# A change to a kernel

A Trainium2 kernel in Tile. Each change is traced through the code before it is run; then its result is given, and at the end why.

## The inputs

From the reference program:

~~~python
kernel_name = 'mk_recurrent_d2_jaxref_r8_415e50'
~~~

The reference program's inputs, by name, type and shape:

~~~text
L0_attn_x: float32 [8, 512, 128]
L0_attn_Wg: float32 [128, 128]
L0_attn_bg: float32 [128]
L0_attn_Wv: float32 [128, 128]
L0_attn_bv: float32 [128]
L0_attn_Wd: float32 [128, 128]
L0_attn_bd: float32 [128]
L0_ffn_macro_w: float32 [128, 4]
L0_ffn_micro_w: float32 [4, 128, 2]
L0_ffn_gate_w: float32 [8, 128, 256]
L0_ffn_up_w: float32 [8, 128, 256]
L0_ffn_down_w: float32 [8, 256, 128]
L1_attn_Wq: float32 [128, 128]
L1_attn_bq: float32 [128]
L1_attn_Wk: float32 [128, 128]
L1_attn_bk: float32 [128]
L1_attn_Wv: float32 [128, 128]
L1_attn_bv: float32 [128]
L1_attn_Wo: float32 [128, 128]
L1_attn_bo: float32 [128]
L1_ffn_gate_w: float32 [8, 128]
L1_ffn_w1: float32 [8, 128, 128]
L1_ffn_w2: float32 [8, 128, 128]
L1_ffn_w3: float32 [8, 128, 128]
L1_ffn_w1s: float32 [1, 128, 128]
L1_ffn_w2s: float32 [1, 128, 128]
L1_ffn_w3s: float32 [1, 128, 128]
~~~

## The kernel

This version passes the check below.

~~~python
from contextlib import ExitStack
import concourse.bass as bass
import concourse.tile as tile
from concourse import mybir
from concourse.masks import make_identity
from concourse._compat import with_exitstack
F32 = mybir.dt.float32
F32R = mybir.dt.float32r
F16 = mybir.dt.float16
I32 = mybir.dt.int32
AF = mybir.ActivationFunctionType
ALU = mybir.AluOpType
AX = mybir.AxisListType
PSUM = bass.MemoryType.PSUM
DRAM = bass.MemoryType.DRAM
P = 128
B = 8
S = 512
C = S // P
PARTS = ((0, 4), (4, 4))
ALL = 1000
PLAN = (
    ("pA", 4), ("const", 1), ("pA", ALL), ("pB", 4), ("wgu", 1), ("pB", ALL),
    ("f0A", ALL), ("rA", ALL), ("rB", ALL), ("late", ALL),
    ("mA", ALL), (("f0B", "sA"), (2, 3)), ("sA", ALL), ("f0B", ALL), ("mB", ALL), (("f1A", "sB"), (1, 2)),
    ("f1A", ALL), ("sB", ALL), ("f1B", ALL), ("aA", ALL), ("zA", ALL), ("aB", ALL), ("zB", ALL),
)
E0 = 4
E1 = 8
CLIPPED = "tile index compared with clipped cumulative counts, computed on chip"
@with_exitstack
def kernel_body(
    ctx: ExitStack,
    tc: tile.TileContext,
    x: bass.AP,
    wp0: bass.AP,
    wr0: bass.AP,
    wgu: bass.AP,
    wdn: bass.AP,
    wp1: bass.AP,
    wvo: bass.AP,
    wr1: bass.AP,
    w13: bass.AP,
    w2s: bass.AP,
    bcol: bass.AP,
    bo: bass.AP,
    out: bass.AP,
):
    nc = tc.nc
    cst = ctx.enter_context(tc.tile_pool(name="cst", bufs=1))
    per = ctx.enter_context(tc.tile_pool(name="per", bufs=1))
    wk = ctx.enter_context(tc.tile_pool(name="wk", bufs=2))
    sm = ctx.enter_context(tc.tile_pool(name="sm", bufs=1))
    dr = ctx.enter_context(tc.tile_pool(name="dr", bufs=1, space=DRAM))
    ps = ctx.enter_context(tc.tile_pool(name="ps", bufs=1, space=PSUM))
    BANKS = {"f": 4, "m": 2, "a": 2}
    def bank(kind, shape):
        return ps.tile(shape, F32, tag=kind, name="ps_" + kind, bufs=BANKS[kind])
    def ring(shape):
        return wk.tile(shape, F32, tag="ring", name="ring", bufs=9)
    XB = [per.tile([P, C, P], F32, name="x", tag=f"x{b}") for b in range(B)]
    def load_x(b):
        nc.sync.dma_start(out=XB[b], in_=x[b].rearrange("(c p) d -> p c d", p=P))
    def load(src, shape, name):
        t = cst.tile(shape, F32, name=name)
        nc.sync.dma_start(out=t, in_=src)
        return t
    def split(src, cols, name, eng, raw_tile, chunk=512):
        hi = cst.tile([P, cols], F32R, name=name + "h", tag=name + "h")
        lo = cst.tile([P, cols], F32R, name=name + "l", tag=name + "l")
        raws = []
        for c0 in range(0, cols, chunk):
            c1 = min(cols, c0 + chunk)
            raw = raw_tile([P, chunk])
            nc.sync.dma_start(out=raw[:, 0 : c1 - c0], in_=src[:, c0:c1])
            raws.append((c0, c1, raw))
        def parts():
            for c0, c1, raw in raws:
                nc.scalar.copy(hi[:, c0:c1], raw[:, 0 : c1 - c0])
                eng.tensor_tensor(
                    lo[:, c0:c1], raw[:, 0 : c1 - c0], hi[:, c0:c1], ALU.subtract
                )
        return hi, lo, parts
    x1d = dr.tile([B, P, C, P], F32, name="x1d")
    load_x(0)
    load_x(1)
    WR0 = cst.tile([P, P], F32, name="WR0")
    nc.scalar.dma_start(out=WR0, in_=wr0)
    BC = cst.tile([P, 6], F32, name="BC")
    nc.scalar.dma_start(out=BC, in_=bcol)
    load_x(2)
    load_x(3)
    WP0h, WP0l, wp0_parts = split(wp0, 3 * P, "WP0", nc.vector, ring)
    for b in range(4, B):
        load_x(b)
    WGUh, WGUl, wgu_parts = split(wgu, E0 * 1024, "WGU", nc.gpsimd, ring)
    WDN = load(wdn, [P, 2 * E1 * P], "WDN")
    ident = cst.tile([P, P], F32, name="ident")
    make_identity(nc, ident)
    mhalf = cst.tile([P, 16], F32, name="mhalf")
    nc.gpsimd.memset(mhalf, -0.5)
    ii = cst.tile([P, 40], I32, name="ii")
    nc.gpsimd.iota(ii, pattern=[[1, 40]], base=0, channel_multiplier=0)
    lowt = ring([P, P])
    nc.gpsimd.memset(lowt, 1.0)
    nc.gpsimd.affine_select(
        out=lowt, in_=lowt, compare_op=ALU.is_gt, fill=0.0, base=0,
        pattern=[[1, P]], channel_multiplier=-1,
    )
    zero = cst.tile([P, P + 3], F32, name="zero")
    nc.vector.memset(zero, 0.0)
    ones16 = cst.tile([P, P], F16, name="ones16")
    nc.vector.memset(ones16, 1.0)
    ones = cst.tile([P, 8], F32, name="ones")
    nc.vector.memset(ones, 1.0)
    smask = {}
    for E in (E0, E1):
        m = cst.tile([P, E, 16], F32, name=f"smask{E}")
        nc.vector.memset(m, 1.0)
        nc.vector.memset(m[:, :, 0:1], 0.0)
        smask[E] = m
    iof = cst.tile([P, 40], F32, name="iof")
    sli = cst.tile([P, 48], I32, name="sli")
    nc.gpsimd.iota(sli, pattern=[[P, 48]], base=0, channel_multiplier=1)
    slot = cst.tile([P, 48], F32, name="slot")
    ltri = cst.tile([P, P], F16, name="ltri")
    caus = cst.tile([P, P], F32, name="caus")
    pref = cst.tile([P, 8], F32, name="pref")
    hb = cst.tile([P, 2], F32, name="hb")
    def constants():
        nc.vector.tensor_copy(iof, ii)
        nc.vector.tensor_copy(slot, sli)
        nc.vector.tensor_copy(ltri, lowt)
        nc.vector.tensor_tensor(caus, lowt, ident, ALU.add)
        nc.vector.tensor_scalar(pref, iof[:, 0:8], -1.0, 8.0, ALU.mult, ALU.add)
        nc.vector.tensor_scalar(hb, BC[:, 0:2], 0.5, None, ALU.mult)
        wp0_parts()
    def layernorm(src, rows, nt):
        st = sm.tile([P, nt, 6], F32, tag="st", name="st", bufs=4)
        mv = sm.tile([P, nt, 2], F32, tag="mv", name="mv", bufs=4)
        for i in range(nt):
            nc.vector.bn_stats(out=st[:, i, :], in_=src[:, i, :])
        for i in range(nt):
            nc.vector.bn_aggr(out=mv[:, i, :], in_=st[:, i, :])
        ve = sm.tile([P, nt], F32, tag="ve", name="ve", bufs=4)
        nc.vector.tensor_scalar(ve, mv[:, :, 1], 1e-5, None, ALU.add)
        rs = sm.tile([P, nt], F32, tag="rs", name="rs", bufs=4)
        nc.gpsimd.tensor_tensor(rs, ve, mhalf[:, 0:nt], ALU.pow)
        nm = sm.tile([P, nt], F32, tag="nm", name="nm", bufs=4)
        nc.vector.scalar_tensor_tensor(nm, mv[:, :, 0], -1.0, rs, ALU.mult, ALU.mult)
        for i in range(nt):
            nc.scalar.activation(
                rows[:, i, 0:P], src[:, i, :], AF.Identity, bias=nm[:, i : i + 1],
                scale=rs[:, i : i + 1],
            )
    def transposed(rows, fu, kind):
        tp = bank(kind, [P, S])
        for i in range(C):
            nc.tensor.transpose(tp[:, i * P : (i + 1) * P], rows[:, i, 0:P], ident)
        nc.scalar.copy(fu, tp)
        return tp
    def halves(fu):
        hi = wk.tile([P, S], F32R, tag="xh", name="xh", bufs=2)
        lo = wk.tile([P, S], F32R, tag="xl", name="xl", bufs=2)
        nc.scalar.copy(hi, fu)
        nc.vector.tensor_tensor(lo, fu, hi, ALU.subtract)
        return hi, lo
    def gath(shape=(P, C, P)):
        return wk.tile(list(shape), F32, tag="gath", name="gath", bufs=5)
    def mm3(ps, lh, ll, rh, rl):
        nc.tensor.matmul(ps, lh, rh, start=True, stop=False)
        nc.tensor.matmul(ps, lh, rl, start=False, stop=False)
        nc.tensor.matmul(ps, ll, rh, start=False, stop=True)
    def first_max(sc, nt, E, pfx):
        mx = sm.tile([P, nt], F32, tag=pfx + "mx", name="mx")
        nc.vector.tensor_reduce(mx, sc, AX.X, ALU.max)
        eq = sm.tile([P, nt, E], F32, tag="fm" "eq", name="eq")
        nc.vector.tensor_tensor(
            eq, sc, mx[:, :, None].to_broadcast([P, nt, E]), ALU.is_equal
        )
        nc.vector.tensor_tensor(
            eq, eq, pref[:, None, 0:E].to_broadcast([P, nt, E]), ALU.mult
        )
        km = sm.tile([P, nt], F32, tag="fm" "km", name="km")
        nc.vector.tensor_reduce(km, eq, AX.X, ALU.max)
        oh = sm.tile([P, nt, E], F16, tag=pfx + "oh", name="oh")
        nc.vector.tensor_tensor(
            oh, eq, km[:, :, None].to_broadcast([P, nt, E]), ALU.is_equal
        )
        return mx, oh
    def routing(nt, E, ohk, NT, stride, pfx, kind):
        K = len(ohk)
        if K == 1:
            ohs = ohk[0]
        else:
            ohs = sm.tile([P, nt, E], F16, tag="os", name="os")
            nc.vector.tensor_tensor(ohs, ohk[0], ohk[1], ALU.add)
        rp = bank(kind, [P, 2, nt * E])
        flat = ohs.rearrange("p t e -> p (t e)")
        nc.tensor.matmul(rp[:, 1, :], ones16, flat, start=True, stop=True)
        nc.tensor.matmul(rp[:, 0, :], ltri, flat, start=True, stop=True)
        cnt = sm.tile([P, E, nt], F32, tag="cn", name="cn")
        nc.vector.tensor_copy(cnt, rp[:, 1, :].rearrange("p (t e) -> p e t", e=E))
        inc = sm.tile([P, E, nt], F32, tag="in", name="in")
        msk = smask[E] if nt == 16 else None
        nc.vector.tensor_tensor_scan(
            inc.rearrange("p e t -> p (e t)"), msk.rearrange("p e t -> p (e t)"),
            cnt.rearrange("p e t -> p (e t)"), 0.0, ALU.mult, ALU.add,
        )
        ni = sm.tile([P, E], I32, tag="ni", name="ni")
        nc.vector.tensor_scalar(ni, inc[:, :, nt - 1], 127.0, None, ALU.add)
        tl = sm.tile([P, E], I32, tag="tl", name="tl")
        nc.vector.tensor_single_scalar(tl, ni, 7, ALU.arith_shift_right)
        tlf = sm.tile([P, E], F32, tag="tf", name="tf")
        nc.vector.tensor_copy(tlf, tl)
        cs = sm.tile([P, E], F32, tag="cs", name="cs")
        nc.vector.tensor_tensor_scan(cs, ones[:, 0:E], tlf, 0.0, ALU.mult, ALU.add)
        ge = sm.tile([1, NT, E - 1], F32, tag="ge", name="ge")
        nc.vector.tensor_tensor(
            ge, iof[0:1, 0:NT, None].to_broadcast([1, NT, E - 1]),
            cs[0:1, None, 0 : E - 1].to_broadcast([1, NT, E - 1]), ALU.is_ge,
        )
        gs = sm.tile([1, NT], F32, tag="gs", name="gs")
        nc.vector.tensor_reduce(gs, ge, AX.X, ALU.add)
        eo = sm.tile([1, NT], I32, tag=pfx + "eo", name="eo", bufs=2)
        nc.vector.tensor_scalar(eo, gs, float(stride), None, ALU.mult)
        bs = sm.tile([P, E], F32, tag="bs", name="bs")
        nc.vector.tensor_tensor(bs, cs, tlf, ALU.subtract)
        ex = sm.tile([P, E, nt], F32, tag="ex", name="ex")
        nc.vector.tensor_tensor(ex, inc, cnt, ALU.subtract)
        nc.vector.scalar_tensor_tensor(
            ex, bs[:, :, None].to_broadcast([P, E, nt]), 128.0, ex, ALU.mult, ALU.add
        )
        pm = sm.tile([P, nt, E], F32, tag="pm", name="pm")
        nc.vector.tensor_tensor(
            pm, rp[:, 0, :].rearrange("p (t e) -> p t e", e=E),
            ex.rearrange("p e t -> p t e"), ALU.add,
        )
        pf = sm.tile([P, K, nt], F32, tag="pf", name="pf")
        for k in range(K):
            pk = sm.tile([P, nt, E], F32, tag="pk", name="pk")
            nc.vector.tensor_tensor(pk, pm, ohk[k], ALU.mult)
            nc.vector.tensor_reduce(pf[:, k, :], pk, AX.X, ALU.add)
        pi = sm.tile([P, K, nt], I32, tag=pfx + "pi", name="pi", bufs=2)
        nc.vector.tensor_copy(pi, pf)
        hm = sm.tile([P, K, nt], F32, tag=pfx + "hm", name="hm")
        last = nc.vector.scalar_tensor_tensor(
            hm, slot[:, None, 0 : K * nt].rearrange("p o (k t) -> p (o k) t", k=K),
            float(-K * nt * P), pf, ALU.add, ALU.subtract,
        )
        return pi, eo, hm, last.ins
    def fetch(dst, src, row0):
        nc.sync.dma_start(
            out=dst, in_=src[row0 : row0 + S, :].rearrange("(c p) d -> p c d", p=P)
        )
    def sorted_rows(name, NT, width):
        return dr.tile([NT * P, width], F32, name=name)
    def clear(d, width, i0, i1):
        nc.sync.dma_start(
            out=d[i0 * P : i1 * P, :].rearrange("(t p) d -> p t d", p=P),
            in_=zero[:, None, 0:width].to_broadcast([P, i1 - i0, width]),
        )
    def scatter(dst, col, src, group):
        r = nc.gpsimd.indirect_dma_start(
            out=dst, out_offset=bass.IndirectOffsetOnAxis(ap=col, axis=0), in_=src,
            in_offset=None,
        )
        tc.add_to_no_dep_group(group, r.ins)
        tc.declare_no_dep(r.ins, group=group, reason="each row of the table goes to a slot of its own")
    def pipeline(n, stages):
        depth = max(sk for _, sk in stages)
        held = {}
        for step in range(n + depth):
            for fn, sk in stages:
                j = step - sk
                if 0 <= j < n:
                    fn(j, held.setdefault(j, {}))
            held.pop(step - depth, None)
            yield
    def reg_offsets(eo, j, n, hi):
        _, vs = nc.values_load_multi_w_load_instructions(
            eo[0:1, j : j + n], [mybir.EngineType.PE], min_val=0, max_val=hi,
            skip_runtime_bounds_check_because=CLIPPED,
        )
        return vs
    ST = []
    for p_, (b0, nb) in enumerate(PARTS):
        nt = nb * C
        ST.append({
            "dx0": sorted_rows(f"dx0_{p_}", nt + E0 - 1, P + 3),
            "dx1": sorted_rows(f"dx1_{p_}", 2 * nt + E1 - 1, P + 2),
        })
    def pre0(pi_):
        b0, nb = PARTS[pi_]
        nt = nb * C
        s = ST[pi_]
        rows = []
        W01 = sm.tile([P, nt, 2], F32, tag="W01", name="W01")
        er = sm.tile([P, nt, 12], F32, tag="er", name="er")
        if pi_ == 1:
            rows_b = per.tile([P, nb, C, P + 3], F32, tag="V", name="rows_b")
        s["T"] = []
        for b in range(nb):
            if pi_ == 0:
                rb = per.tile([P, C, P + 3], F32, name="rows", tag="rows", bufs=4)
            else:
                rb = rows_b[:, b, :, :]
            rows.append(rb)
            layernorm(XB[b0 + b], rb, C)
            yield
        for b in range(nb):
            bt = slice(b * C, (b + 1) * C)
            fu = per.tile([P, S], F32, name="fu0", tag=f"h{b0 + b}")
            transposed(rows[b], fu, "f")
            s["T"].append(fu)
            rp = bank("f", [P, C, P])
            for i in range(C):
                nc.tensor.matmul(
                    rp[:, i, :], fu[:, i * P : (i + 1) * P], WR0, start=True, stop=True
                )
            nc.scalar.activation(er[:, bt, :], rp[:, :, 0:12], AF.Exp, scale=-1.0)
            yield
        nc.vector.tensor_scalar(er, er, 1.0, None, ALU.add)
        sg = sm.tile([P, nt, E0], F32, tag="sg", name="sg")
        nc.vector.reciprocal(sg, er[:, :, 0:E0])
        mx, oh = first_max(sg, nt, E0, "a")
        NT = nt + E0 - 1
        s["NT0"] = NT
        us = sm.tile([P, nt, 2, E0], F32, tag="us", name="us")
        nc.vector.tensor_tensor(
            us, er[:, :, E0:12].rearrange("p t (g j) -> p t j g", j=2),
            oh[:, :, None, :].to_broadcast([P, nt, 2, E0]), ALU.mult,
        )
        u = sm.tile([P, nt, 2], F32, tag="u", name="u")
        nc.vector.tensor_reduce(u, us, AX.X, ALU.add)
        nc.vector.reciprocal(u, u)
        s["r0"] = routing(nt, E0, [oh], NT, 1024, "a", "f")
        v = sm.tile([P, nt], F32, tag="v", name="v")
        nc.vector.tensor_scalar(v, mx, 1e-9, None, ALU.add)
        nc.vector.reciprocal(v, v)
        nc.vector.tensor_tensor(v, v, mx, ALU.mult)
        d = sm.tile([P, nt], F32, tag="d", name="d")
        nc.vector.tensor_reduce(d, u, AX.X, ALU.add)
        nc.vector.tensor_scalar(d, d, 1e-9, None, ALU.add)
        nc.vector.reciprocal(d, d)
        nc.vector.tensor_tensor(d, d, v, ALU.mult)
        nc.vector.tensor_tensor(
            W01, u, d[:, :, None].to_broadcast([P, nt, 2]), ALU.mult
        )
        posi = s["r0"][0]
        for b in range(nb):
            bt = slice(b * C, (b + 1) * C)
            nc.vector.tensor_copy(rows[b][:, :, P : P + 2], W01[:, bt, :])
            nc.vector.tensor_copy(rows[b][:, :, P + 2], s["r0"][2][:, 0, bt])
        for t in range(nt):
            scatter(s["dx0"], posi[:, 0, t : t + 1], rows[t // C][:, t % C, :], f"s0{pi_}")
            yield
    def recur(pi_):
        b0, nb = PARTS[pi_]
        s = ST[pi_]
        s["s"] = []
        kind = "a"
        for b in range(nb):
            hi, lo = halves(s["T"][b])
            pj = []
            for j in range(3):
                ps = bank(kind, [P, S])
                mm3(ps, WP0h[:, j * P : (j + 1) * P], WP0l[:, j * P : (j + 1) * P], hi, lo)
                t = ring([P, S])
                if j == 2:
                    nc.scalar.activation(t, ps, AF.Tanh, bias=BC[:, 2:3])
                else:
                    nc.scalar.activation(t, ps, AF.Tanh, bias=hb[:, j : j + 1], scale=0.5)
                pj.append(t)
            td, tg, tv = pj
            nc.vector.tensor_scalar(td, td, 0.499, 0.5, ALU.mult, ALU.add)
            nc.vector.scalar_tensor_tensor(tg, tg, 1.0, tv, ALU.add, ALU.mult)
            h = ring([P, S])
            nc.vector.tensor_tensor_scan(h, td, tg, 0.0, ALU.mult, ALU.add)
            sp = bank(kind, [P, C, P])
            for i in range(C):
                nc.tensor.transpose(sp[:, i, :], h[:, i * P : (i + 1) * P], ident)
            st = per.tile([P, C, P], F32, name="st", tag=f"h{b0 + b}")
            nc.scalar.activation(st, sp, AF.Copy, scale=0.5)
            s["s"].append(st)
            yield
    def ffn0(pi_):
        s = ST[pi_]
        NT = s["NT0"]
        eo = s["r0"][1]
        home = PARTS[pi_][1] * S
        dy = dr.tile([home + NT * P, P], F32, name=f"dy0_{pi_}")
        s["dy0"] = dy
        offs = {}
        def load(j, t):
            if j % 8 == 0:
                vs = reg_offsets(eo, j, min(8, NT - j), 1024 * (E0 - 1))
                for i, v in enumerate(vs):
                    offs[j + i] = v
            t["x"] = wk.tile([P, P + 3], F32, tag="xg", name="xg", bufs=6)
            ld = nc.sync.dma_start(out=t["x"], in_=s["dx0"][j * P : (j + 1) * P, :])
            if pi_ == 0:
                with tc.issue_after(ld.ins):
                    next(lates, None)
        def xpose(j, t):
            tp = bank("f", [P, P])
            nc.tensor.transpose(tp, t["x"][:, 0:P], ident)
            t["hi"] = wk.tile([P, P], F32R, tag="gh", name="gh", bufs=3)
            t["lo"] = wk.tile([P, P], F32R, tag="gl", name="gl", bufs=3)
            nc.scalar.copy(t["hi"], tp)
            nc.vector.tensor_tensor(t["lo"], tp, t["hi"], ALU.subtract)
        def gateup(j, t):
            v = offs[j]
            g = bank("f", [P, 512])
            u = bank("f", [P, 512])
            for ps, off in ((g, 0), (u, 512)):
                wh = WGUh[:, bass.ds(v + off, 512)]
                wl = WGUl[:, bass.ds(v + off, 512)]
                nc.tensor.matmul(ps, t["hi"], wh, start=True, stop=False)
                nc.tensor.matmul(ps, t["hi"], wl, start=False, stop=False)
                nc.tensor.matmul(ps, t["lo"], wh, start=False, stop=True)
            h = wk.tile([P, 512], F32, tag="sl", name="sl", bufs=3)
            nc.scalar.activation(h, g, AF.Silu)
            for e in range(2):
                c = slice(e * 256, (e + 1) * 256)
                nc.vector.scalar_tensor_tensor(
                    h[:, c], u[:, c], t["x"][:, P + e : P + e + 1], h[:, c],
                    ALU.mult, ALU.mult,
                )
            t["h"] = h
        def hpose(j, t):
            hp = bank("f", [P, 4, P])
            for i in range(4):
                nc.tensor.transpose(hp[:, i, :], t["h"][:, i * P : (i + 1) * P], ident)
            t["hT"] = wk.tile([P, 4, P], F32, tag="hT", name="hT")
            nc.scalar.copy(t["hT"][:, 0:2, :], hp[:, 0:2, :])
            nc.vector.tensor_copy(t["hT"][:, 2:4, :], hp[:, 2:4, :])
        def down(j, t):
            yp = bank("f", [P, P])
            vd = offs[j] // 2
            for i in range(4):
                nc.tensor.matmul(
                    yp, t["hT"][:, i, :], WDN[:, bass.ds(vd + i * P, P)],
                    start=(i == 0), stop=(i == 3),
                )
            y = wk.tile([P, P], F32, tag="y0", name="y0", bufs=12)
            nc.scalar.copy(y, yp)
            di = sm.tile([P, 1], I32, tag="di", name="di", bufs=4)
            nc.vector.scalar_tensor_tensor(
                di, slot[:, j : j + 1], float(home), t["x"][:, P + 2 : P + 3], ALU.add, ALU.add
            )
            scatter(dy, di, y, f"o0{pi_}")
        yield from pipeline(NT, [(load, 0), (hpose, 4), (xpose, 2), (gateup, 3), (down, 4)])
    def mid(pi_):
        b0, nb = PARTS[pi_]
        nt = nb * C
        s = ST[pi_]
        rows = []
        W01 = sm.tile([P, nt, 2], F32, tag="W01", name="W01")
        LG = sm.tile([P, nt, E1 + 1], F32, tag="LG", name="LG")
        if pi_ == 0:
            fus = per.tile([P, nb, S], F32, tag="fu", name="fu")
            Vs = per.tile([P, nb, C, P + 2], F32, tag="V", name="V")
        else:
            fus = cst.tile([P, nb, S], F32, tag="WGUh", name="fu")
            Vs = cst.tile([P, nb, C, 129], F32, tag="WGUl", name="V")
        s["fu"] = [fus[:, b, :] for b in range(nb)]
        s["V"] = [Vs[:, b, :, 0:129] for b in range(nb)]
        def norm(b):
            xb = XB[b0 + b]
            yg = gath()
            fetch(yg, s["dy0"], b * S)
            nc.scalar.activation(yg, yg, AF.Silu)
            nc.vector.tensor_tensor(yg, s["s"][b], yg, ALU.mult)
            nc.vector.tensor_tensor(xb, xb, yg, ALU.add)
            nc.sync.dma_start(out=x1d[b0 + b], in_=xb)
            rb = per.tile([P, C, P + 2], F32, name="rows", tag="rows", bufs=4)
            rows.append(rb)
            layernorm(xb, rb, C)
        def values(b):
            fu = s["fu"][b]
            V = s["V"][b]
            lp = transposed(rows[b], fu, "m")
            vp = bank("m", [P, C, P])
            for c in range(C):
                x_ = fu[:, c * P : (c + 1) * P]
                nc.tensor.matmul(
                    lp[:, c * E1 : (c + 1) * E1], x_, late["WVR"][:, P : P + E1],
                    start=True, stop=True,
                )
                nc.tensor.matmul(vp[:, c, :], x_, late["WVR"][:, 0:P], start=True, stop=True)
            nc.scalar.copy(
                LG[:, b * C : (b + 1) * C, 0:E1],
                lp[:, 0 : C * E1].rearrange("p (c e) -> p c e", e=E1),
            )
            nc.vector.tensor_tensor(
                V[:, :, 0:P], vp, late["bva"][:, None, :].to_broadcast([P, C, P]), ALU.add
            )
            nc.gpsimd.memset(V[:, :, P : P + 1], 1.0)
        for b in range(nb + 1):
            if b < nb:
                norm(b)
                yield
            if b > 0:
                values(b - 1)
                yield
        m0, oh0 = first_max(LG[:, :, 0:E1], nt, E1, "b")
        L2 = sm.tile([P, nt, E1], F32, tag="L2", name="L2")
        nc.vector.scalar_tensor_tensor(L2, oh0, -3e38, LG[:, :, 0:E1], ALU.mult, ALU.add)
        m1, oh1 = first_max(L2, nt, E1, "c")
        NT = 2 * nt + E1 - 1
        s["NT1"] = NT
        s["r1"] = routing(nt, E1, [oh0, oh1], NT, 384, "b", "m")
        nc.vector.tensor_copy(LG[:, :, E1], m1)
        nc.vector.tensor_tensor(
            LG, LG, m0[:, :, None].to_broadcast([P, nt, E1 + 1]), ALU.subtract
        )
        nc.scalar.activation(LG, LG, AF.Exp)
        m = sm.tile([P, nt], F32, tag="lm", name="lm")
        nc.vector.tensor_reduce(m, LG[:, :, 0:E1], AX.X, ALU.add)
        nc.vector.reciprocal(W01[:, :, 0], m)
        nc.vector.tensor_tensor(W01[:, :, 1], LG[:, :, E1], W01[:, :, 0], ALU.mult)
        s["mid"] = rows, W01
        yield
    def send1(pi_):
        b0, nb = PARTS[pi_]
        s = ST[pi_]
        rows, W01 = s["mid"]
        posi1 = s["r1"][0]
        for b in range(nb):
            bt = slice(b * C, (b + 1) * C)
            r2 = wk.tile([P, C, P + 2], F32, tag="r2", name="r2", bufs=3)
            nc.vector.tensor_copy(r2[:, :, 0:P], rows[b][:, :, 0:P])
            for k, r in enumerate((rows[b], r2)):
                nc.vector.tensor_copy(r[:, :, P], W01[:, bt, k])
                nc.vector.tensor_copy(r[:, :, P + 1], s["r1"][2][:, k, bt])
            for k, r in enumerate((rows[b], r2)):
                for i in range(C):
                    t = b * C + i
                    scatter(s["dx1"], posi1[:, k, t : t + 1], r[:, i, :], f"s1{pi_}")
                    yield
    def attn(pi_):
        b0, nb = PARTS[pi_]
        s = ST[pi_]
        s["at"] = [None] * nb
        s["sh"] = [None] * nb
        def feats(b, t):
            with tc.issue_after(s["r1"][3]):
                t["hi"], t["lo"] = halves(s["fu"][b])
            qk = []
            for j in range(2):
                ps = bank("a", [P, S])
                w = slice(j * P, (j + 1) * P)
                mm3(ps, late["WP1h"][:, w], late["WP1l"][:, w], t["hi"], t["lo"])
                e = ring([P, S])
                nc.scalar.activation(e, ps, AF.Exp, bias=BC[:, 3 + j : 4 + j])
                r = ring([P, S])
                nc.scalar.activation(r, ps, AF.Relu, bias=BC[:, 3 + j : 4 + j])
                nc.vector.scalar_tensor_tensor(r, e, 1.0, r, ALU.min, ALU.add)
                qk.append(r)
            t["q"], t["k"] = qk
        def shared(b, t):
            gp = bank("a", [P, S])
            mm3(gp, late["WP1h"][:, 2 * P : 3 * P], late["WP1l"][:, 2 * P : 3 * P], t["hi"], t["lo"])
            up = bank("a", [P, S])
            mm3(up, late["WP1h"][:, 3 * P : 4 * P], late["WP1l"][:, 3 * P : 4 * P], t["hi"], t["lo"])
            hs = wk.tile([P, S], F32, tag="hs", name="hs", bufs=1)
            nc.scalar.activation(hs, gp, AF.Silu)
            nc.vector.tensor_tensor(hs, up, hs, ALU.mult)
            t["hs"] = hs
        def shared_down(b, t):
            fp = bank("a", [P, C, P])
            for i in range(C):
                nc.tensor.matmul(
                    fp[:, i, :], t["hs"][:, i * P : (i + 1) * P], late["W2S"], start=True, stop=True
                )
            sh = per.tile([P, C, P], F32, name="sh", tag=f"x{b0 + b}")
            nc.scalar.copy(sh, fp)
            s["sh"][b] = sh
        def scores(b, t):
            kp = bank("a", [P, C - 1, P])
            for i in range(C - 1):
                nc.tensor.transpose(kp[:, i, :], t["k"][:, i * P : (i + 1) * P], ident)
            t["kn"] = ring([P, C - 1, P])
            nc.scalar.copy(t["kn"], kp)
            ap_ = bank("a", [P, C, P])
            for i in range(C):
                c = slice(i * P, (i + 1) * P)
                nc.tensor.matmul(ap_[:, i, :], t["k"][:, c], t["q"][:, c], start=True, stop=True)
            t["A"] = ring([P, C, P])
            nc.vector.tensor_tensor(
                t["A"], ap_, caus[:, None, :].to_broadcast([P, C, P]), ALU.mult
            )
        def states(b, t):
            V = s["V"][b]
            kp = bank("a", [P, C - 1, 129])
            t["kv"] = []
            for c in range(C - 1):
                nc.tensor.matmul(kp[:, c, :], t["kn"][:, c, :], V[:, c, :], start=True, stop=True)
            for c in range(C - 1):
                kv = wk.tile([P, 129], F32, tag="kv", name="kv", bufs=4)
                if c == 0:
                    nc.scalar.copy(kv, kp[:, c, :])
                else:
                    nc.vector.tensor_tensor(kv, kp[:, c, :], t["kv"][-1], ALU.add)
                t["kv"].append(kv)
        def outs(b, t):
            V = s["V"][b]
            at = per.tile([P, C, P], F32, name="at", tag=f"h{b0 + b}")
            for i2 in range(C // 2):
                op_ = bank("a", [P, 2, 129])
                for i in range(2):
                    c = 2 * i2 + i
                    nc.tensor.matmul(
                        op_[:, i, :], t["A"][:, c, :], V[:, c, :], start=True, stop=(c == 0)
                    )
                    if c > 0:
                        nc.tensor.matmul(
                            op_[:, i, :], t["q"][:, c * P : (c + 1) * P], t["kv"][c - 1],
                            start=False, stop=True,
                        )
                rd = sm.tile([P, 2], F32, tag="rd", name="rd", bufs=2)
                nc.vector.tensor_scalar(rd, op_[:, :, 128], 1e-6, None, ALU.add)
                nc.vector.reciprocal(rd, rd)
                for i in range(2):
                    nc.vector.scalar_tensor_tensor(
                        at[:, 2 * i2 + i, :], op_[:, i, 0:P], rd[:, i : i + 1], late["BO"],
                        ALU.mult, ALU.add,
                    )
            s["at"][b] = at
        yield from pipeline(
            nb,
            [(scores, 1), (feats, 0), (states, 1), (shared, 0), (outs, 1), (shared_down, 0)],
        )
    def ffn1(pi_):
        s = ST[pi_]
        NT = s["NT1"]
        eo = s["r1"][1]
        home = 2 * PARTS[pi_][1] * S
        dy = dr.tile([home + NT * P, P], F32, name=f"dy1_{pi_}")
        s["dy1"] = dy
        offs = {}
        W = lambda q: min(2, NT - 2 * q)
        def load(q, t):
            j = 2 * q
            if j % 8 == 0:
                vs = reg_offsets(eo, j, min(8, NT - j), 384 * (E1 - 1))
                for i, v in enumerate(vs):
                    offs[j + i] = v
            n = W(q)
            t["x"] = wk.tile([P, 2, P + 2], F32, tag="xg", name="xg", bufs=6)
            nc.sync.dma_start(
                out=t["x"][:, 0:n, :],
                in_=s["dx1"][j * P : (j + n) * P, :].rearrange("(i p) d -> p i d", p=P),
            )
        def xpose(q, t):
            n = W(q)
            tp = bank("f", [P, 2, P])
            for i in range(n):
                nc.tensor.transpose(tp[:, i, :], t["x"][:, i, 0:P], ident)
            t["xT"] = wk.tile([P, 2, P], F32, tag="xt1", name="xt1", bufs=2)
            nc.scalar.copy(t["xT"][:, 0:n, :], tp[:, 0:n, :])
        def gateup(q, t):
            n = W(q)
            gu = bank("f", [P, 2, 256])
            for i in range(n):
                nc.tensor.matmul(
                    gu[:, i, :], t["xT"][:, i, :], late["W13"][:, bass.ds(offs[2 * q + i], 256)],
                    start=True, stop=True,
                )
            h = wk.tile([P, 2, P], F32, tag="sl", name="sl", bufs=3)
            for i in range(n):
                sc = t["x"][:, i, P : P + 1]
                nc.scalar.activation(h[:, i, :], gu[:, i, 0:P], AF.Silu, scale=sc)
                nc.vector.scalar_tensor_tensor(
                    h[:, i, :], gu[:, i, P:256], sc, h[:, i, :], ALU.mult, ALU.mult
                )
            t["h"] = h
        def hpose(q, t):
            n = W(q)
            hp = bank("f", [P, 2, P])
            for i in range(n):
                nc.tensor.transpose(hp[:, i, :], t["h"][:, i, :], ident)
            t["hT"] = wk.tile([P, 2, P], F32, tag="hT", name="hT")
            nc.vector.tensor_copy(t["hT"][:, 0:n, :], hp[:, 0:n, :])
        def down(q, t):
            n = W(q)
            j = 2 * q
            yp = bank("f", [P, 2, P])
            for i in range(n):
                nc.tensor.matmul(
                    yp[:, i, :], t["hT"][:, i, :], late["W13"][:, bass.ds(offs[j + i] + 256, P)],
                    start=True, stop=True,
                )
            di = sm.tile([P, 2], I32, tag="di", name="di", bufs=4)
            nc.vector.scalar_tensor_tensor(
                di[:, 0:n], slot[:, j : j + n], float(home), t["x"][:, 0:n, P + 1], ALU.add, ALU.add
            )
            for i in range(n):
                y = wk.tile([P, P], F32, tag="y0", name="y0", bufs=12)
                nc.scalar.copy(y, yp[:, i, :])
                scatter(dy, di[:, i : i + 1], y, f"o1{pi_}")
        yield from pipeline((NT + 1) // 2, [(load, 0), (hpose, 5), (xpose, 2), (gateup, 3), (down, 5)])
    def fin(pi_):
        b0, nb = PARTS[pi_]
        s = ST[pi_]
        for b in range(nb):
            xb = gath()
            nc.sync.dma_start(out=xb, in_=x1d[b0 + b])
            ya = gath()
            yb = gath()
            fetch(ya, s["dy1"], b * S)
            fetch(yb, s["dy1"], (nb + b) * S)
            nc.vector.tensor_tensor(ya, ya, yb, ALU.add)
            nc.vector.tensor_tensor(ya, ya, s["sh"][b], ALU.add)
            nc.scalar.activation(ya, ya, AF.Silu)
            nc.vector.tensor_tensor(ya, ya, s["at"][b], ALU.mult)
            nc.vector.tensor_tensor(ya, ya, xb, ALU.add)
            nc.sync.dma_start(out=out[b0 + b].rearrange("(c p) d -> p c d", p=P), in_=ya)
            yield
    late = {}
    def late_loads():
        WVO = gath([P, 2 * P])
        nc.sync.dma_start(out=WVO, in_=wvo)
        WVR = cst.tile([P, P + E1], F32, name="WVR")
        bva = cst.tile([P, P], F32, name="bva")
        nc.sync.dma_start(out=WVR[:, P : P + E1], in_=wr1)
        late["WP1h"], late["WP1l"], parts = split(wp1, 4 * P, "WP1", nc.vector, gath)
        yield
        for p_ in range(len(PARTS)):
            NT = 2 * PARTS[p_][1] * C + E1 - 1
            for i0 in range(0, NT, 8):
                clear(ST[p_]["dx1"], P + 2, i0, min(NT, i0 + 8))
                yield
                if p_ == 0 and i0 == 8:
                    vop = bank("m", [P, P])
                    nc.tensor.matmul(vop, WVO[:, 0:P], WVO[:, P : 2 * P], start=True, stop=True)
                    nc.vector.tensor_copy(WVR[:, 0:P], vop)
                    bvb = gath([P, P])
                    nc.vector.tensor_copy(bvb, BC[:, 5:6].to_broadcast([P, P]))
                    vbp = bank("m", [P, P])
                    nc.tensor.matmul(vbp, bvb, WVO[:, P : 2 * P], start=True, stop=True)
                    nc.vector.tensor_copy(bva, vbp)
                    late.update(WVR=WVR, bva=bva)
                    parts()
        late["W13"] = load(w13, [P, E1 * 384], "W13")
        yield
        late["W2S"] = load(w2s, [P, P], "W2S")
        BO = cst.tile([P, P], F32, name="BO")
        nc.sync.dma_start(out=BO, in_=bo.partition_broadcast(P))
        late["BO"] = BO
    lates = late_loads()
    def run(g, n=1000):
        for _ in range(n):
            try:
                next(g)
            except StopIteration:
                return False
        return True
    def merge(*gs):
        live = [[g, n] for g, n in gs]
        while live:
            live = [e for e in live if run(*e)]
    for p_, (b0, nb) in enumerate(PARTS):
        clear(ST[p_]["dx0"], P + 3, 0, nb * C + E0 - 1)
    streams = {
        "pA": pre0(0), "pB": pre0(1), "rA": recur(0), "rB": recur(1), "f0A": ffn0(0),
        "f0B": ffn0(1), "mA": mid(0), "mB": mid(1), "aA": attn(0), "aB": attn(1),
        "f1A": ffn1(0), "f1B": ffn1(1), "zA": fin(0), "zB": fin(1), "late": lates,
        "sA": send1(0), "sB": send1(1),
    }
    def once(f):
        f()
        yield
    streams["const"] = once(constants)
    streams["wgu"] = once(wgu_parts)
    for name, n in PLAN:
        if isinstance(name, tuple):
            merge(*((streams[x], k) for x, k in zip(name, n)))
        else:
            run(streams[name], n)
_OUTS = [((B, S, P), "float32")]
def _layout(i):
    import numpy as np
    f = lambda n: np.asarray(i[n])
    a = {}
    a["x"] = f("L0_attn_x")
    a["wp0"] = np.concatenate([f("L0_attn_Wd").T, f("L0_attn_Wg").T, f("L0_attn_Wv").T], 1)
    wr = np.zeros((P, P), a["x"].dtype)
    wr[:, 0:E0] = f("L0_ffn_macro_w")
    wr[:, E0:12] = f("L0_ffn_micro_w").transpose(1, 0, 2).reshape(P, 8)
    a["wr0"] = wr
    g = f("L0_ffn_gate_w").reshape(E0, 2, P, 256)
    u = f("L0_ffn_up_w").reshape(E0, 2, P, 256)
    a["wgu"] = np.stack([g, u], 1).transpose(3, 0, 1, 2, 4).reshape(P, E0 * 1024)
    a["wdn"] = f("L0_ffn_down_w").reshape(E1, 2, P, P).transpose(2, 0, 1, 3).reshape(P, 2 * E1 * P)
    a["wp1"] = np.concatenate(
        [f("L1_attn_Wq").T, f("L1_attn_Wk").T, f("L1_ffn_w1s")[0], f("L1_ffn_w3s")[0]], 1
    )
    a["wvo"] = np.concatenate([f("L1_attn_Wv"), f("L1_attn_Wo").T], 1)
    a["wr1"] = f("L1_ffn_gate_w").T
    a["w13"] = (
        np.concatenate([f("L1_ffn_w1"), f("L1_ffn_w3"), f("L1_ffn_w2")], 2)
        .transpose(1, 0, 2).reshape(P, E1 * 384)
    )
    a["w2s"] = f("L1_ffn_w2s")[0]
    a["bcol"] = np.stack(
        [f("L0_attn_bd"), f("L0_attn_bg"), f("L0_attn_bv"), f("L1_attn_bq"), f("L1_attn_bk"),
         f("L1_attn_bv")], 1
    )
    a["bo"] = f("L1_attn_bo")
    return a
_ORDER = ["x", "wp0", "wr0", "wgu", "wdn", "wp1", "wvo", "wr1", "w13", "w2s", "bcol", "bo"]
def kernel(**inputs):
    import numpy as _np
    import concourse.bacc as _bacc
    import concourse.tile as _tile
    from concourse import mybir as _mybir
    from concourse.bass_utils import run_bass_kernel_spmd as _run
    laid = _layout(inputs)
    nc = _bacc.Bacc("TRN2", target_bir_lowering=False, num_devices=1)
    arrays, args = {}, []
    for name in _ORDER:
        a = _np.ascontiguousarray(laid[name])
        arrays[f"in_{name}_dram"] = a
        args.append(nc.dram_tensor(f"in_{name}_dram", a.shape, _mybir.dt.from_np(a.dtype), kind="ExternalInput").ap())
    for i, (shape, dtype) in enumerate(_OUTS):
        dt = _mybir.dt.from_np(_np.dtype(dtype))
        args.append(nc.dram_tensor(f"out_{i}_dram", shape, dt, kind="ExternalOutput").ap())
    with _tile.TileContext(nc, schedule_with_timeline_sim=True) as tc:
        kernel_body(tc, *args)
    r = _run(nc, [arrays], core_ids=[0])
    got = tuple(r.results[0][f"out_{i}_dram"] for i in range(len(_OUTS)))
    return got[0]
~~~

## The check

Each version is built for the chip and then run in the instruction-level simulator with its race detector on. The run must end, and the outputs must be finite and agree with the reference within bounds. A version can fail by a data race, a semaphore race, a deadlock, NaN or inf, wrong values, a read of memory that it has not written, or a refusal by the build. The simulator fills memory that was never written with NaN and refuses most reads of bytes that still belong to an earlier tile. Tile gives a tile its slot at its first write; tiles of one tag take their slots in the order in which the code first writes them, while other ready work may be reordered; a deadlock over slots is found when the kernel is built.

## Change 1, to the kernel above

~~~diff
--- before.py
+++ after.py
@@ -20,9 +20,9 @@
 PARTS = ((0, 4), (4, 4))
 ALL = 1000
 PLAN = (
-    ("pA", 4), ("const", 1), ("pA", ALL), ("pB", 4), ("wgu", 1), ("pB", ALL),
+    ("pA", ALL), ("const", 1), ("pB", ALL), ("wgu", 1),
     ("f0A", ALL), ("rA", ALL), ("rB", ALL), ("late", ALL),
-    ("mA", ALL), (("f0B", "sA"), (2, 3)), ("sA", ALL), ("f0B", ALL), ("mB", ALL), (("f1A", "sB"), (1, 2)),
+    ("mA", ALL), ("f0B", ALL), ("mB", ALL), ("sA", ALL), (("f1A", "sB"), (1, 2)),
     ("f1A", ALL), ("sB", ALL), ("f1B", ALL), ("aA", ALL), ("zA", ALL), ("aB", ALL), ("zB", ALL),
 )
 E0 = 4
@@ -58,6 +58,8 @@
         return ps.tile(shape, F32, tag=kind, name="ps_" + kind, bufs=BANKS[kind])
     def ring(shape):
         return wk.tile(shape, F32, tag="ring", name="ring", bufs=9)
+    def gath(shape=(P, C, P)):
+        return wk.tile(list(shape), F32, tag="gath", name="gath", bufs=5)
     XB = [per.tile([P, C, P], F32, name="x", tag=f"x{b}") for b in range(B)]
     def load_x(b):
         nc.sync.dma_start(out=XB[b], in_=x[b].rearrange("(c p) d -> p c d", p=P))
@@ -93,7 +95,11 @@
     WP0h, WP0l, wp0_parts = split(wp0, 3 * P, "WP0", nc.vector, ring)
     for b in range(4, B):
         load_x(b)
-    WGUh, WGUl, wgu_parts = split(wgu, E0 * 1024, "WGU", nc.gpsimd, ring)
+    early = per.tile([P, 4, 512], F32, tag="fu", name="early")
+    spare = [early[:, c, :] for c in range(4)]
+    WGUh, WGUl, wgu_parts = split(
+        wgu, E0 * 1024, "WGU", nc.gpsimd, lambda sh: spare.pop() if spare else gath(sh)
+    )
     WDN = load(wdn, [P, 2 * E1 * P], "WDN")
     ident = cst.tile([P, P], F32, name="ident")
     make_identity(nc, ident)
@@ -165,8 +171,6 @@
         nc.scalar.copy(hi, fu)
         nc.vector.tensor_tensor(lo, fu, hi, ALU.subtract)
         return hi, lo
-    def gath(shape=(P, C, P)):
-        return wk.tile(list(shape), F32, tag="gath", name="gath", bufs=5)
     def mm3(ps, lh, ll, rh, rl):
         nc.tensor.matmul(ps, lh, rh, start=True, stop=False)
         nc.tensor.matmul(ps, lh, rl, start=False, stop=False)
~~~

### Trace

1. Hunks in order.
 - PLAN, first row: `("pA", 4), ("const", 1), ("pA", ALL), ("pB", 4), ("wgu", 1), ("pB", ALL)` becomes `("pA", ALL), ("const", 1), ("pB", ALL), ("wgu", 1)`. It touches every tile that `constants()` fills.
 - PLAN, third row: `sA` moves behind `f0B` and `mB`. It touches tags `rows`, `W01`, `bhm`, `bpi`.
 - `gath` is defined earlier, with the same body, tag `gath`, 5 slots.
 - WGU raw chunks leave `ring` for `early` (`per`, tag `fu`, [P,4,512]) and `gath`.
 - The old `gath` definition goes.

2. Raw chunks. `E0 * 1024` is 4096 columns, so there are 8 chunks of 512. Trips 0 to 3 pop `early[:, 3, :]` down to `early[:, 0, :]`; trips 4 to 7 call `gath([P, 512])`, taking 4 of 5 slots. Each chunk is 2048 bytes per partition, and a `gath` slot of [P, 4, 128] F32 is also 2048. `early` is 8192 bytes, the size of `fus` [P, 4, 512] under the same tag. The pools do not grow.

3. Can a later user of those slots stall? `fus` is first written in `mid(0)`, after `wgu_parts` in code, and the chunk readers are the ScalarE copy and the GpSimd subtract of `parts()`. `late_loads` takes `gath` for WVO and four WP1 chunks. WVO takes the fifth slot and the rest wait for those same readers. None of these readers needs a late tile, so no cycle arises. `WGUh` and `WGUl` are written before `ffn0` reads them.

4. `ring` now holds the WP0 chunk (384 columns, one trip) and `lowt`, 2 of 9 slots. Its demand drops, and `recur` comes after `constants()`.

5. Does delayed `sA` deadlock? `mid(0)` leaves 4 tiles in tag `rows` (bufs 4) with readers in `send1(0)`. `mid(1)` writes four more before `send1(0)` in code. `send1(0)` reads `rows`, `W01` and `s["r1"]`, and its only new tile is `r2`, a separate tag. None of its inputs comes from `mid(1)`. Since ready work may be reordered past a blocked first write, the releases can arrive: B's first row waits for A's scatters, which need only A's routing. `W01` and `bhm` with one slot wait on the same readers; `bpi` has 2. The printed lines show added waiting and no closed cycle.

6. The first PLAN row by hand. `pre0(0)` yields 4 times after `layernorm`, one per batch; the old plan stopped there and ran `constants()`. Now `run(streams["pA"], 1000)` goes on through 4 transpose trips, the Exp and the reciprocal, into `first_max(sg, nt, E0, "a")`, with nt = 16.

7. Who writes `pref` before that? `first_max` contains `pref[:, None, 0:E].to_broadcast([P, nt, E])`. The only write is `nc.vector.tensor_scalar(pref, iof[:, 0:8], -1.0, 8.0, ...)`, inside `constants()`. The tile declaration before it writes nothing. `constants()` is wrapped in `once` and runs only at `("const", 1)`, after `pA` is exhausted. The read is traced first, so no earlier write exists for it to depend on; the later write becomes a write after that read.

8. More of the same in `routing` for part 0. `nc.tensor.matmul(rp[:, 0, :], ltri, flat, ...)` reads `ltri`; `ge` reads `iof[0:1, 0:NT, None]` with NT = 19; `hm` reads `slot`. All three are filled only in `constants()`. `ones16`, `ones`, `smask`, `mhalf` and `ident` are written at top level, so those uses are safe. `hb` is first read in `recur`, after const. Part B runs after const and is sound.

9. Can reordering save step 7? Dependencies follow traced order: the read precedes the write, so moving the write ahead would break the write-after-read edge. The first affected instruction is the VectorE multiply in `first_max`, where `pref` has no bytes of its own and unwritten memory is NaN. Since a slot is given at the first write, the read may instead be stuck at build time for want of a slot, with the write waiting behind it; that would be reported as a deadlock.

10. Weighing. Steps 2 to 5 close. Steps 7 and 8 hold on every schedule: `pref`, then `ltri`, `iof` and `slot`, are read ahead of their only writers. The forecast is a failure by a read of never-written memory, with a build-time stall as second possibility and NaN behind it.

Verdict before the run: it reads memory that it has not written, or goes out of bounds (chance of passing: 3 in 100).

### Result

The version read memory that it had not written, or went out of bounds.

~~~text
RuntimeError: Attempt to read data for sbuf tensor pref_144 (id: 41) accessed memory that's uninitialized
~~~

## Trying a fix

Steps 6 and 7 found it: `pref_144`, the SBUF tensor in the message, is `pref`, read by `pA` before `("const", 1)` fills it. Moving const ahead of an unbroken `pA` also covers step 8's `ltri`, `iof` and `slot`.

~~~diff
--- before.py
+++ after.py
@@ -21,5 +21,5 @@
 ALL = 1000
 PLAN = (
-    ("pA", ALL), ("const", 1), ("pB", ALL), ("wgu", 1),
+    ("const", 1), ("pA", ALL), ("pB", ALL), ("wgu", 1),
     ("f0A", ALL), ("rA", ALL), ("rB", ALL), ("late", ALL),
     ("mA", ALL), ("f0B", ALL), ("mB", ALL), ("sA", ALL), (("f1A", "sB"), (1, 2)),
~~~

`constants()` reads only `ii`, `sli`, `lowt`, `ident`, `BC` and the WP0 chunk, all written at top level, so every later read has its writer ahead. No space is added. The remaining risk is a fault hidden so far: four `rows` slots held by part A while `mid(1)` asks for four more before `send1(0)`. Its scatters need nothing from `mid(1)` and can be scheduled past the blocked writes, so a pass is likely. Chance of passing: 86 in 100.

The patched version passed the check.

The run confirms that const ahead of `pA` cures the fault, with `early` and the late `sA` kept; the patched version was not run on a chip. The forecast's "reads only" is false: `constants()` also reads `iof` and `WP0h`, which it writes itself first. The four layernorms are no longer traced ahead of the constants; `("pA", 4), ("const", 1), ("pA", ALL)` would keep that, but split `pA`.

## Why change 1 failed

A tile's write must be traced before its read: Tile takes its dependencies in traced order, so a writer traced later becomes a write after that read. The rule comes from the code and the message. Before the change, the stop after four yields protected these lines. A chip would be harmed, since the one-hot and the slot positions would be computed from whatever SBUF held; this was not run.

The trace in hindsight. The forecast was right. Step 7 decided it, and step 8 rightly added three more tiles; the patched version has none of these faults. Step 3 is false in "four WP1 chunks": `split(wp1, 4 * P, ...)` has 512 columns and a chunk of 512, so there is one. `late_loads` takes three `gath` tiles: WVO, that chunk and `bvb`, which the step leaves out. Step 5 is false in "which need only A's routing": the scattered rows also carry `W01`, and `dx1` is cleared first. Its "same readers" is inexact too: `W01` and `bhm` are read in `send1(0)` by the VectorE copies that fill the last columns of the rows, not by the scatters. The message settles step 9's doubt over a stall, because the program was built. The pass bears out, for the build and simulator, what steps 2 to 5 conclude about slots and stalls, since `early` and the late `("sA", ALL)` remain in the patched version.

To carry over. When a plan of generator streams is reordered, list every tile that a setup stream is the first to write, and check that no part of a stream now run before it reads one.
